# A change to a kernel

A Trainium2 kernel in Tile for eight cores. Each change is traced through the code before it is run; then its result is given, and at the end why.

## The inputs

From the reference program:

~~~python
kernel_name = 'mk_prb_d1_jaxref_r4_c24616'
~~~

The reference program's inputs, by name, type and shape, before any split over the cores:

~~~text
L0_attn_x: bfloat16 [4, 2048, 512]
L0_attn_mu_r: bfloat16 [512]
L0_attn_mu_k: bfloat16 [512]
L0_attn_mu_v: bfloat16 [512]
L0_attn_wkv_w: bfloat16 [512]
L0_attn_wkv_u: bfloat16 [512]
L0_attn_Wr: bfloat16 [512, 512]
L0_attn_Wk: bfloat16 [512, 512]
L0_attn_Wv: bfloat16 [512, 512]
L0_attn_Wo: bfloat16 [512, 512]
L0_ffn_W1: bfloat16 [2048, 512]
L0_ffn_W2: bfloat16 [512, 2048]
L0_ffn_W3: bfloat16 [2048, 512]
~~~

## The kernel

This version passes the check below.

~~~python
import numpy as np
import concourse.bass as bass
from concourse import mybir
from concourse.replica_groups import get_cc_xor_peer_info
F32 = mybir.dt.float32
BF = mybir.dt.bfloat16
AF = mybir.ActivationFunctionType
ALU = mybir.AluOpType
AX = mybir.AxisListType
ET = mybir.EngineType
T = 1024
HT = 512
GROUPS = [list(range(8))]
def input_shard_spec():
    return {
        "L0_attn_x": (("core_a", "core_b"), None, None),
        "L0_ffn_W2": (("core_a", "core_b", "hbm"), None),
    }
def _hadamard(n):
    h = np.array([[1.0]])
    while h.shape[0] < n:
        h = np.block([[h, h], [h, -h]])
    return h
def kernel(tc, ins, outs):
    import ml_dtypes
    nc = tc.nc
    V, S, G, PE = nc.vector, nc.scalar, nc.gpsimd, nc.tensor
    out = outs[0][:, :, :].flatten_outer_dims()
    x = ins["L0_attn_x"][:, :, :].flatten_outer_dims()
    pid = nc.partition_id()
    half = pid % 2
    bf = ml_dtypes.bfloat16
    ident_d = nc.inline_tensor(np.eye(128).astype(bf), name="ident_c")
    had_d = nc.inline_tensor(_hadamard(128).astype(bf), name="had_c")
    mask_d = nc.inline_tensor(np.array([[i % 2] for i in range(8)], np.float32), name="mask_c")
    fix = tc.sbuf_pool(name="fix", bufs=1)
    psum = tc.psum_pool(name="ps", bufs=1)
    with fix as fp, psum as pp, tc.manual_schedule(engines={ET.Activation, ET.DVE, ET.PE, ET.Pool}):
        def bank(name, shape=None, dt=F32):
            return pp.tile(shape or [128, 512], dt, name=name, tag="ps", bufs=6)
        def obank(name):
            return pp.tile([128, 512], F32, name=name, tag="o", bufs=2)
        w1t = fp.tile([128, 4, 2048], BF, name="w1t")
        w3t = fp.tile([128, 4, 2048], BF, name="w3t")
        w2all = fp.tile([128, 8, 1024], BF, name="w2all")
        wot = fp.tile([128, 4, 512], BF, name="wot")
        xa = fp.tile([128, 4, T], BF, name="xa")
        kf = fp.tile([128, 4, T], F32, name="kf")
        vb = fp.tile([128, 4, T], BF, name="vb")
        rs = fp.tile([128, 4, T], BF, name="rs")
        ident = fp.tile([128, 128], BF, name="ident")
        st = fp.tile([128, 12], F32, name="st")
        stall = fp.tile([128, 9, 12], F32, name="stall")
        init = fp.tile([128, 12], F32, name="init")
        wv_ = fp.tile([128, 4], BF, name="wv_")
        uv_ = fp.tile([128, 4], BF, name="uv_")
        weff = fp.tile([128, 4], F32, name="weff")
        uh = fp.tile([128, 4], F32, name="uh")
        nweff = fp.tile([128, 4], F32, name="nweff")
        mixr = [fp.tile([128, 2 * (T + 2)], BF, name=f"mixr{h}") for h in range(2)]
        wrt = fp.tile([128, 4, 512], BF, name="wrt")
        hid = {}
        pend = []
        bg = []
        def flush():
            while pend:
                pend.pop(0)()
        credit = [0.0]
        def fill(budget):
            credit[0] += budget
            while bg and credit[0] >= bg[0][0] / 2:
                c, f = bg.pop(0)
                f()
                credit[0] -= c
            if not bg:
                credit[0] = 0.0
        def mm(b, w, hf, i):
            for c in range(4):
                PE.matmul(b[:], w[:, c, i * 128 : (i + 1) * 128], xa[:, c, hf * HT : (hf + 1) * HT], start=c == 0, stop=c == 3)
        def silu(g):
            sg = fp.tile([128, HT], BF, name="sg", tag="sg", bufs=3)
            S.activation(out=sg[:], in_=g[:], func=AF.Silu)
            return sg
        def mul(hf, i, sg, u, pool):
            h = (pool or fp).tile([128, HT], BF, name="hid", tag=f"hid{hf}", bufs=16)
            V.tensor_tensor(out=h[:], in0=sg[:], in1=u[:], op=ALU.mult)
            hid[hf, i] = h
        def up(hf, i, pool=None, banks=bank):
            g, u = banks("g"), banks("u")
            mm(g, w1t, hf, i)
            mm(u, w3t, hf, i)
            sg = silu(g)
            flush()
            pend.append(lambda: mul(hf, i, sg, u, pool))
        S.preload_act_table_set("natural_log_exp_and_others")
        V.memset(stall[:, 0, 0:4], -1e38)
        V.memset(stall[:, 0, 4:8], 1.0)
        V.memset(stall[:, 0, 8:12], 0.0)
        p1 = tc.sbuf_pool(name="p1", bufs=1)
        with p1 as p:
            xt = p.tile([128, 8, 512], BF, name="xt")
            wtile = p.tile([128, 512], BF, name="wtile")
            G.memset(wtile[:], 1.0)
            xprev = p.tile([1, 512], BF, name="xprev")
            mask = p.tile([1, 1], F32, name="mask")
            had = p.tile([128, 128], BF, name="had")
            iota = p.tile([128, T], F32, name="iota")
            wkt = p.tile([128, 4, 512], BF, name="wkt")
            wvt = p.tile([128, 4, 512], BF, name="wvt")
            w2s = p.tile([128, 16, 64], BF, name="w2s")
            w2raw = p.tile([128, 16, 64], BF, name="w2raw")
            mus = p.tile([128, 3, 4], BF, name="mus")
            muf = p.tile([128, 3, 4], F32, name="muf")
            base = half * T
            def load_x(c, eng):
                eng.dma_start(
                    out=xt[:, 2 * c : 2 * c + 2, :],
                    in_=x[bass.ds(base + c * 256, 256), :].rearrange("(n p) f -> p n f", p=128),
                )
            load_x(0, nc.sync)
            load_x(1, S)
            S.dma_start(out=ident[:], in_=ident_d[:, :])
            S.dma_start(out=wv_[:], in_=ins["L0_attn_wkv_w"][:].rearrange("(k p) -> p k", p=128))
            G.dma_start(out=xprev[:], in_=x[bass.ds(half * (T - 1), 1), :])
            G.dma_start(out=mask[:], in_=mask_d[bass.ds(pid, 1), :])
            load_x(2, S)
            for m, nm in enumerate(("L0_attn_mu_k", "L0_attn_mu_v", "L0_attn_mu_r")):
                G.dma_start(out=mus[:, m, :], in_=ins[nm][:].rearrange("(k p) -> p k", p=128))
            def load_ffn(c, a=0, b=512):
                sl = slice(c * 512 + a, c * 512 + b)
                nc.sync.dma_start_transpose(out=w1t[:, :, sl], in_=ins["L0_ffn_W1"][sl, :])
                nc.sync.dma_start_transpose(out=w3t[:, :, sl], in_=ins["L0_ffn_W3"][sl, :])
            load_ffn(0, 0, 256)
            load_x(3, nc.sync)
            load_ffn(0, 256, 512)
            nc.sync.dma_start_transpose(out=wkt[:], in_=ins["L0_attn_Wk"][:, :])
            nc.sync.dma_start_transpose(out=w2raw[:], in_=ins["L0_ffn_W2"][:, :])
            nc.sync.dma_start_transpose(out=wvt[:], in_=ins["L0_attn_Wv"][:, :])
            G.dma_start(out=had[:], in_=had_d[:, :])
            G.dma_start(out=uv_[:], in_=ins["L0_attn_wkv_u"][:].rearrange("(k p) -> p k", p=128))
            for c in range(1, 4):
                load_ffn(c)
            nc.sync.dma_start_transpose(out=wrt[:], in_=ins["L0_attn_Wr"][:, :])
            nc.sync.dma_start_transpose(out=wot[:], in_=ins["L0_attn_Wo"][:, :])
            stt = p.tile([128, 8, 6], F32, name="stt")
            mv = p.tile([128, 8, 2], F32, name="mv")
            rstd = p.tile([128, 8], F32, name="rstd")
            xb = p.tile([128, 4, T + 2], BF, name="xb")
            mhalf = p.tile([128, 2], F32, name="mhalf")
            G.memset(mhalf[:], -0.5)
            G.iota(iota[:], pattern=[[-1, T]], base=T - 1, channel_multiplier=0, allow_small_or_imprecise_dtypes=True)
            pts = {}
            epst = p.tile([128, 1], F32, name="epst")
            V.memset(epst[:], 1e-5)
            def rsqrt_act(o_, v_, eps):
                S.activation(out=o_, in_=v_, func=AF.Ln, bias=eps)
                S.activation(out=o_, in_=o_, func=AF.Exp, scale=-0.5)
            def ln_stat(g):
                s2 = slice(2 * g, 2 * g + 2)
                for n in range(2 * g, 2 * g + 2):
                    V.bn_stats(out=stt[:, n, :], in_=xt[:, n, :])
                for n in range(2 * g, 2 * g + 2):
                    V.bn_aggr(out=mv[:, n, :], in_=stt[:, n, :])
                if g < 2:
                    rsqrt_act(rstd[:, s2], mv[:, s2, 1], epst[:])
                else:
                    G.tensor_scalar(out=rstd[:, s2], in0=mv[:, s2, 1], scalar1=1e-5, scalar2=None, op0=ALU.add)
                    G.tensor_tensor(out=rstd[:, s2], in0=rstd[:, s2], in1=mhalf[:], op=ALU.pow)
            def ln_norm(g):
                for n in range(2 * g, 2 * g + 2):
                    V.tensor_scalar(out=xt[:, n, :], in0=xt[:, n, :], scalar1=mv[:, n, 0:1], scalar2=rstd[:, n : n + 1], op0=ALU.subtract, op1=ALU.mult)
            def ln_tp(g):
                pt = obank("pt")[:].bitcast(BF).rearrange("p (c t) -> p c t", c=4)
                for m in range(2):
                    for c in range(4):
                        PE.transpose(pt[:, c, m * 128 : (m + 1) * 128], xt[:, 2 * g + m, c * 128 : (c + 1) * 128], ident[:])
                S.copy(out=xa[:, :, g * 256 : (g + 1) * 256], in_=pt[:])
                pts[g] = pt
            def shift(g):
                w_ = 256 if g < 3 else 255
                V.tensor_copy(out=xb[:, :, g * 256 + 1 : g * 256 + 1 + w_], in_=pts[g][:, :, 0:w_])
            sp_ = p.tile([1, 6], F32, name="sp_")
            mp_ = p.tile([1, 2], F32, name="mp_")
            rp_ = p.tile([1, 1], F32, name="rp_")
            xnp = p.tile([1, 512], BF, name="xnp")
            zt = [p.tile([128, T], F32, name=f"z{j}") for j in range(4)]
            wb = obank("warm")
            def warm(k):
                for _ in range(k):
                    PE.matmul(wb[:], wtile[:, 0:128], wtile[:], start=True, stop=True)
            def t_stat(n):
                V.bn_stats(out=stt[:, n, :], in_=xt[:, n, :])
                V.bn_aggr(out=mv[:, n, :], in_=stt[:, n, :])
                rsqrt_act(rstd[:, n : n + 1], mv[:, n, 1:2], epst[:])
            def t_norm(n):
                V.tensor_scalar(out=xt[:, n, :], in0=xt[:, n, :], scalar1=mv[:, n, 0:1], scalar2=rstd[:, n : n + 1], op0=ALU.subtract, op1=ALU.mult)
            def t_tp(n):
                pt = (obank if n < 2 else bank)("pt")[:, 0:256].bitcast(BF).rearrange("p (c t) -> p c t", c=4)
                for c in range(4):
                    PE.transpose(pt[:, c, :], xt[:, n, c * 128 : (c + 1) * 128], ident[:])
                pts[n] = pt
            def t_evac(n):
                S.copy(out=xa[:, :, n * 128 : (n + 1) * 128], in_=pts[n][:])
            def t_shift(n):
                V.tensor_copy(out=xb[:, :, n * 128 + 1 : n * 128 + 129], in_=pts[n][:])
            def mmt(b, w, i, t0, t1):
                for c in range(4):
                    PE.matmul(b[:, t0:t1], w[:, c, i * 128 : (i + 1) * 128], xa[:, c, t0:t1], start=c == 0, stop=c == 3)
            warm(18)
            t_stat(0)
            t_stat(1)
            S.activation(out=weff[:], in_=wv_[:], func=AF.Exp)
            t_norm(0)
            t_tp(0)
            t_stat(2)
            t_evac(0)
            t_norm(1)
            t_tp(1)
            t_stat(3)
            t_evac(1)
            gs = [bank("g") for _ in range(2)]
            us = [bank("u") for _ in range(2)]
            t_norm(2)
            mmt(gs[0], w1t, 0, 0, 128)
            mmt(gs[1], w1t, 1, 0, 128)
            t_tp(2)
            t_evac(2)
            t_norm(3)
            mmt(gs[0], w1t, 0, 128, 256)
            mmt(gs[1], w1t, 1, 128, 256)
            t_tp(3)
            t_evac(3)
            S.preload_act_table_set("silu_and_others")
            V.bn_stats(out=sp_[:], in_=xprev[:])
            V.bn_aggr(out=mp_[:], in_=sp_[:])
            G.tensor_scalar(out=rp_[:], in0=mp_[:, 1:2], scalar1=1e-5, scalar2=None, op0=ALU.add)
            G.tensor_tensor(out=rp_[:], in0=rp_[:], in1=mhalf[0:1, 0:1], op=ALU.pow)
            G.tensor_tensor(out=rp_[:], in0=rp_[:], in1=mask[:], op=ALU.mult)
            for n in range(3):
                t_shift(n)
            V.tensor_copy(out=muf[:], in_=mus[:])
            V.tensor_scalar(out=weff[:], in0=weff[:], scalar1=-1.0, scalar2=None, op0=ALU.mult)
            V.tensor_scalar(out=nweff[:], in0=weff[:], scalar1=-1.0, scalar2=None, op0=ALU.mult)
            V.tensor_scalar(out=xnp[:], in0=xprev[:], scalar1=mp_[:, 0:1], scalar2=rp_[:, 0:1], op0=ALU.subtract, op1=ALU.mult)
            t_shift(3)
            mmt(us[0], w3t, 0, 0, 256)
            mmt(us[1], w3t, 1, 0, 256)
            mmt(gs[0], w1t, 0, 256, 512)
            mmt(gs[1], w1t, 1, 256, 512)
            pv = obank("pv")
            pvb = pv[:, 0:4].bitcast(BF)
            for c in range(4):
                PE.transpose(pvb[:, 2 * c : 2 * c + 1], xnp[0:1, c * 128 : (c + 1) * 128], ident[0:1, 0:1])
            V.tensor_copy(out=xb[:, :, 0:1], in_=pvb.rearrange("p (c t) -> p c t", t=2)[:, :, 0:1])
            G.tensor_scalar(out=zt[2][:], in0=iota[:], scalar1=weff[:, 2:3], scalar2=None, op0=ALU.mult)
            dd = [p.tile([128, 4, HT], BF, name=f"dd{h}") for h in range(2)]
            def diff(hf):
                sl = slice(hf * HT, (hf + 1) * HT)
                V.tensor_tensor(out=dd[hf][:], in0=xa[:, :, sl], in1=xb[:, :, sl], op=ALU.subtract)
            def mix_mul(m, hf, eng, dst=None):
                t = dst if dst is not None else p.tile([128, 4, HT], BF, name="mixt", tag="mixt", bufs=3)
                for c in range(4):
                    if eng is S:
                        S.activation(out=t[:, c, :], in_=dd[hf][:, c, :], func=AF.Copy, scale=muf[:, m, c : c + 1])
                    else:
                        eng.tensor_scalar(out=t[:, c, :], in0=dd[hf][:, c, :], scalar1=muf[:, m, c : c + 1], scalar2=None, op0=ALU.mult)
                return t
            def mix_add(t, hf, eng):
                eng.tensor_tensor(out=t[:], in0=t[:], in1=xb[:, :, hf * HT : (hf + 1) * HT], op=ALU.add)
            def proj(t, w, dst, hf):
                for j in range(4):
                    b = bank("pb")
                    for c in range(4):
                        PE.matmul(b[:], w[:, c, j * 128 : (j + 1) * 128], t[:, c, :], start=c == 0, stop=c == 3)
                    S.copy(out=dst[:, j, hf * HT : (hf + 1) * HT], in_=b[:])
            nmx = p.tile([128, 4], F32, name="nmx")
            nm2 = p.tile([128, 8], F32, name="nm2")
            et = [xt[:, 2 * j : 2 * j + 2, :].rearrange("p n f -> p (n f)") for j in range(4)]
            def zadd(j, hf):
                sl = slice(hf * HT, (hf + 1) * HT)
                if j < 2:
                    V.scalar_tensor_tensor(out=zt[j][:, sl], in0=iota[:, sl], scalar=weff[:, j : j + 1], in1=kf[:, j, sl], op0=ALU.mult, op1=ALU.add)
                else:
                    G.tensor_tensor(out=zt[j][:, sl], in0=zt[j][:, sl], in1=kf[:, j, sl], op=ALU.add)
            def zred(j, hf):
                sl = slice(hf * HT, (hf + 1) * HT)
                V.tensor_reduce(out=nm2[:, 2 * j + hf : 2 * j + hf + 1], in_=zt[j][:, sl], axis=AX.X, op=ALU.max, negate=True)
            mr = [m_[:, 0:2048].rearrange("p (c t) -> p c t", c=4) for m_ in mixr]
            mmt(us[0], w3t, 0, 256, 512)
            mmt(us[1], w3t, 1, 256, 512)
            diff(0)
            mk0 = mix_mul(0, 0, V)
            mix_add(mk0, 0, V)
            for i in range(2):
                sg = silu(gs[i])
                pend.append(lambda i=i, sg=sg: mul(0, i, sg, us[i], None))
            g2, u2 = bank("g"), bank("u")
            mm(g2, w1t, 0, 2)
            mm(u2, w3t, 0, 2)
            mv0 = mix_mul(1, 0, S)
            sg2 = silu(g2)
            flush()
            pend.append(lambda: mul(0, 2, sg2, u2, None))
            ln_stat(2)
            ln_stat(3)
            flush()
            ln_norm(2)
            ln_norm(3)
            G.tensor_scalar(out=zt[3][:], in0=iota[:], scalar1=weff[:, 3:4], scalar2=None, op0=ALU.mult)
            proj(mk0, wkt, kf, 0)
            ln_tp(2)
            ln_tp(3)
            mix_add(mv0, 0, V)
            shift(2)
            shift(3)
            ta = p.tile([128, 16, 64], F32, name="ta")
            tb = p.tile([128, 16, 64], F32, name="tb")
            for q in range(2):
                b = bank("wb")
                PE.matmul(b[:], had[:], w2raw[:, 8 * q : 8 * q + 8, :].rearrange("p a d -> p (a d)"), start=True, stop=True)
                S.activation(out=ta[:, 8 * q : 8 * q + 8, :].rearrange("p a d -> p (a d)"), in_=b[:], func=AF.Copy, scale=float(1.0 / np.sqrt(2048.0)))
            bfly = []
            src, dst = ta, tb
            for lv, h in enumerate((1, 2, 4, 8)):
                d_ = w2s if lv == 3 else dst
                sv = src[:].rearrange("p (g z h) d -> p g z (h d)", z=2, h=h)
                dv = d_[:].rearrange("p (g z h) d -> p g z (h d)", z=2, h=h)
                for o_, op in ((0, ALU.add), (1, ALU.subtract)):
                    bfly.append((dv[:, :, o_, :], sv[:, :, 0, :], sv[:, :, 1, :], op))
                src, dst = d_, src
            def butterfly(k):
                for _ in range(k):
                    o_, a_, b_, op = bfly.pop(0)
                    G.tensor_tensor(out=o_, in0=a_, in1=b_, op=op)
            for j in (2, 3):
                zadd(j, 0)
            butterfly(4)
            diff(1)
            mk1 = mix_mul(0, 1, V)
            mix_add(mk1, 1, V)
            mv1 = mix_mul(1, 1, S)
            proj(mv0, wvt, vb, 0)
            mix_add(mv1, 1, V)
            proj(mk1, wkt, kf, 1)
            for j in (0, 1):
                zadd(j, 0)
                zred(j, 0)
            S.preload_act_table_set("exp_and_others")
            proj(mv1, wvt, vb, 1)
            for j in (2, 3):
                zadd(j, 1)
            butterfly(4)
            for j in range(4):
                if j < 2:
                    zadd(j, 1)
                else:
                    zred(j, 0)
                zred(j, 1)
                V.tensor_tensor(out=nmx[:, j : j + 1], in0=nm2[:, 2 * j : 2 * j + 1], in1=nm2[:, 2 * j + 1 : 2 * j + 2], op=ALU.min)
                S.activation(out=et[j], in_=zt[j][:], func=AF.Exp, bias=nmx[:, j : j + 1], accum_out=st[:, 4 + j : 5 + j])
            mix_mul(2, 0, V, mr[0])
            V.tensor_scalar(out=st[:, 0:4], in0=nmx[:], scalar1=-1.0, scalar2=None, op0=ALU.mult)
            mix_add(mr[0], 0, G)
            for j in range(4):
                V.scalar_tensor_tensor(out=et[j], in0=et[j], scalar=1.0, in1=vb[:, j, :], op0=ALU.mult, op1=ALU.mult, accum_out=st[:, 8 + j : 9 + j])
            S.preload_act_table_set("silu_and_others")
            up(0, 3)
            up(0, 4)
            mix_mul(2, 1, V, mr[1])
            mix_add(mr[1], 1, V)
            flush()
            up(0, 5, banks=obank)
            V.tensor_scalar(out=uh[:], in0=uv_[:], scalar1=0.5, scalar2=None, op0=ALU.mult)
        with tc.collective(replica_groups=GROUPS, shared_outs=[stall[:]], sems=1) as cc:
            inc = cc.remote_dma_broadcast_einops(stall[:, 1:9, :], st[:], remote_sem=cc.sems[0], repeat="R p f -> S p R f")
            cc.wait_inc(cc.sems[0], inc, acquire=[stall[:]])
        with tc.collective(replica_groups=GROUPS, shared_outs=[w2all[:]], sems=1) as cc:
            inc = cc.remote_dma_broadcast_einops(w2all[:], w2s[:].rearrange("p a d -> p (a d)"), remote_sem=cc.sems[0], repeat="R p f -> S p R f")
            cc.wait_inc(cc.sems[0], inc, acquire=[w2all[:]])
        slot = half * pid
        p2 = tc.sbuf_pool(name="p2", bufs=1, reuse_waits="tile")
        with p2 as p:
            w2v = w2all[:].rearrange("p r (a d) -> p r a d", d=64)
            PT = [p.tile([128, T + 1], F32, name=f"P{j}") for j in range(4)]
            AT = [p.tile([128, T], F32, name=f"A{j}") for j in range(4)]
            EB = [p.tile([128, T], BF, name=f"E{j}") for j in range(4)]
            AA = [mixr[j // 2][:, (j % 2) * (T + 2) : (j % 2) * (T + 2) + T + 1] for j in range(4)]
            xr = p.tile([128, 8, 512], BF, name="xr")
            o1 = [p.tile([128, 512], F32, name=f"o1_{n}") for n in range(4)]
            def upq(q, i):
                b = bank("gu")
                t0 = HT + q * 256
                for k, w in enumerate((w1t, w3t)):
                    for c in range(4):
                        PE.matmul(b[:, k * 256 : (k + 1) * 256], w[:, c, i * 128 : (i + 1) * 128], xa[:, c, t0 : t0 + 256], start=c == 0, stop=c == 3)
                sg = fp.tile([128, HT], BF, name="sg", tag="sg", bufs=3)
                S.activation(out=sg[:, 0:256], in_=b[:, 0:256], func=AF.Silu)
                flush()
                def mulq():
                    h = p.tile([128, 256], BF, name="hidq", tag="hidq", bufs=32)
                    V.tensor_tensor(out=h[:], in0=sg[:, 0:256], in1=b[:, 256:512], op=ALU.mult)
                    hid[q + 1, i] = h
                pend.append(mulq)
            def ffn_mm(o, n, stop, c0=0, c1=512):
                hf, q = (0, n) if n < 4 else ((n - 2) // 2, n % 2)
                for i in range(16):
                    PE.matmul(o[:, c0:c1], hid[hf, i][:, q * 128 : (q + 1) * 128], w2v[:, c0 // 64 : c1 // 64, i, :], start=i == 0, stop=stop and i == 15)
            def wo_mm(o, n, start, c0=0, c1=512):
                for j in range(4):
                    PE.matmul(o[:, c0:c1], rs[:, j, n * 128 : (n + 1) * 128], wot[:, j, c0:c1], start=start and j == 0, stop=j == 3)
            gath = [nc.dram_tensor(f"gath{n}", [7, 128, 512 if n < 6 else 256], BF) for n in range(10)]
            def down0(n):
                o = bank("o")
                ffn_mm(o, n, True)
                pend.append(lambda: V.tensor_tensor(out=o1[n][:], in0=o[:], in1=xr[:, n, :], op=ALU.add))
            def finish(n, k=None, c0=0, c1=512):
                k = n if k is None else k
                o = (bank if n < 2 else obank)("o")
                if n < 4:
                    wo_mm(o, n, True)
                    res = o1[n][:]
                else:
                    res = xr[:, n, c0:c1]
                    ffn_mm(o, n, False, c0, c1)
                    wo_mm(o, n, False, c0, c1)
                ob = p.tile([128, 512], BF, name="ob", tag="ob", bufs=4)
                V.tensor_tensor(out=ob[:, c0:c1], in0=o[:, c0:c1], in1=res, op=ALU.add)
                (nc.sync if n < 4 else S).dma_start(out=out[n * 128 : (n + 1) * 128, c0:c1], in_=ob[:, c0:c1])
                for arm in tc.SwitchCoreId([ET.Pool], n=128):
                    rank = arm.logical % 8
                    if rank == 0:
                        if n == 0:
                            cc.wait_entry_barrier(synchronizes=[g_[:, :, :] for g_ in gath])
                        tot = 0
                        for r in range(1, 8):
                            tot += bin(get_cc_xor_peer_info(arm.logical + r, r, node_id_4=arm.node_id_4).peer_dma_mask).count("1")
                        cc.wait_inc(cc.sems[k], tot, acquire=[gath[k][:, :, :]])
                    else:
                        peer = get_cc_xor_peer_info(arm.logical, rank, node_id_4=arm.node_id_4)
                        cc.remote_dma(
                            gath[k][rank - 1, :, :],
                            ob[:, c0:c1],
                            remote_sem=cc.sems[k],
                            pid=peer.peer_pid,
                            routing_id=peer.peer_routing_id,
                            dma_engine_mask=peer.peer_dma_mask,
                        )
            def fetch(n, k=None, c0=0, c1=512):
                k = n if k is None else k
                nc.sync.dma_start(
                    out=out.rearrange("(r n p) f -> n r p f", r=8, p=128)[n, 1:8, :, c0:c1],
                    in_=gath[k][:, :, :],
                    cond=(pid == 0),
                )
            def a_ini():
                V.tensor_copy(out=init[:], in_=stall[:, bass.ds(slot, 1), :].rearrange("p o f -> p (o f)"))
            def a_step(j):
                P = PT[j]
                V.tensor_copy(out=P[:, 0:1], in_=init[:, j : j + 1])
                V.tensor_tensor_scan(out=P[:, 1:], data0=weff[:, j : j + 1].to_broadcast([128, T]), data1=kf[:, j, :], initial=init[:, j : j + 1], op0=ALU.add, op1=ALU.max)
                G.tensor_tensor(out=kf[:, j, :], in0=kf[:, j, :], in1=P[:, 0:T], op=ALU.subtract)
            def a_min(j):
                V.tensor_scalar(out=AT[j][:], in0=kf[:, j, :], scalar1=nweff[:, j : j + 1], scalar2=0.0, op0=ALU.add, op1=ALU.max)
                V.tensor_scalar(out=PT[j][:, 0:T], in0=kf[:, j, :], scalar1=nweff[:, j : j + 1], scalar2=0.0, op0=ALU.add, op1=ALU.min)
            def a_exp(j):
                S.activation(out=AT[j][:], in_=AT[j][:], func=AF.Exp, scale=-1.0)
                S.activation(out=EB[j][:], in_=PT[j][:, 0:T], func=AF.Exp)
            def burst_a(js, hf):
                flush()
                S.preload_act_table_set("exp_and_others")
                bs = []
                for j in range(4):
                    b = obank("pr") if j >= 2 else bank("pr")
                    for c in range(4):
                        PE.matmul(b[:], wrt[:, c, j * 128 : (j + 1) * 128], mr[hf][:, c, :], start=c == 0, stop=c == 3)
                    bs.append(b)
                for n, j in enumerate(js):
                    a_exp(j)
                    for q in (2 * n, 2 * n + 1):
                        S.activation(out=rs[:, q, hf * HT : (hf + 1) * HT], in_=bs[q][:], func=AF.Tanh, scale=0.5)
                S.preload_act_table_set("silu_and_others")
            def b_bb(j):
                G.tensor_tensor(out=AA[j][:, 1:], in0=EB[j][:], in1=vb[:, j, :], op=ALU.mult)
                V.tensor_copy(out=PT[j][:, 0:1], in_=init[:, 4 + j : 5 + j])
                V.tensor_tensor_scan(out=PT[j][:, 1:], data0=AT[j][:], data1=EB[j][:], initial=init[:, 4 + j : 5 + j], op0=ALU.mult, op1=ALU.add)
            def b_aa(j):
                V.tensor_copy(out=AA[j][:, 0:1], in_=init[:, 8 + j : 9 + j])
                V.tensor_tensor_scan(out=AA[j][:, 1:], data0=AT[j][:], data1=AA[j][:, 1:], initial=init[:, 8 + j : 9 + j], op0=ALU.mult, op1=ALU.add)
            def r_aff(j):
                V.tensor_scalar(out=rs[:, j, :], in0=rs[:, j, :], scalar1=0.5, scalar2=0.5, op0=ALU.mult, op1=ALU.add)
            def burst_b():
                S.preload_act_table_set("natural_log_exp_and_others")
                for j in range(4):
                    S.activation(out=PT[j][:, 0:T], in_=PT[j][:, 0:T], func=AF.Ln)
                    S.activation(out=EB[j][:], in_=PT[j][:, 0:T], func=AF.Exp, scale=-1.0)
                    G.tensor_tensor(out=kf[:, j, :], in0=kf[:, j, :], in1=PT[j][:, 0:T], op=ALU.subtract)
                S.preload_act_table_set("silu_and_others")
            al = {}
            def c_act(j, hf):
                sl = slice(hf * HT, (hf + 1) * HT)
                S.activation(out=kf[:, j, sl], in_=kf[:, j, sl], func=AF.Tanh, bias=uh[:, j : j + 1], scale=0.5)
                al[j, hf] = p.tile([128, HT], BF, name="al", tag="al", bufs=3)
                S.activation(out=al[j, hf][:], in_=kf[:, j, sl], func=AF.Copy, scale=0.5, bias=0.5)
            def c_step(j, hf):
                sl = slice(hf * HT, (hf + 1) * HT)
                R = p.tile([128, HT], BF, name="R", tag="R", bufs=2)
                V.tensor_tensor(out=R[:], in0=AA[j][:, sl], in1=EB[j][:, sl], op=ALU.mult)
                q = p.tile([128, HT], BF, name="q", tag="q", bufs=2)
                V.tensor_tensor(out=q[:], in0=vb[:, j, sl], in1=R[:], op=ALU.subtract)
                V.tensor_tensor(out=q[:], in0=q[:], in1=al[j, hf][:], op=ALU.mult)
                V.tensor_tensor(out=q[:], in0=q[:], in1=R[:], op=ALU.add)
                V.tensor_tensor(out=rs[:, j, sl], in0=rs[:, j, sl], in1=q[:], op=ALU.mult)
            def ups(hf, i0, i1, budget=1.3):
                for i in range(i0, i1):
                    up(hf, i, p if hf else None)
                    fill(budget)
            a_ini()
            a_step(0)
            ups(0, 6, 7)
            a_step(1)
            flush()
            a_min(0)
            ups(0, 7, 8)
            a_step(2)
            flush()
            a_min(1)
            ups(0, 8, 10)
            burst_a((0, 1), 0)
            S.dma_start(out=xr[:], in_=x[bass.ds(half * T, T), :].rearrange("(n p) f -> p n f", p=128))
            a_step(3)
            a_min(2)
            for j in range(2):
                bg.append((2.3, lambda j=j: b_bb(j)))
                if j == 0:
                    bg.append((1.3, lambda: a_min(3)))
                bg.append((2.3, lambda j=j: b_aa(j)))
            ups(0, 10, 13)
            burst_a((2, 3), 1)
            for j in range(2, 4):
                bg.append((2.3, lambda j=j: b_bb(j)))
                bg.append((2.3, lambda j=j: b_aa(j)))
            ups(0, 13, 16, 1.4)
            flush()
            for n in range(4):
                down0(n)
            fill(99)
            burst_b()
            flush()
            for n in range(4):
                r_aff(n)
            todo = [(q, i) for q in range(2) for i in range(16)]
            def upqs(k, budget):
                for _ in range(k):
                    upq(*todo.pop(0))
                    fill(budget)
            for j in range(4):
                c_act(j, 0)
                bg.append((1.9, lambda j=j: c_step(j, 0)))
                upqs(2, 0.8)
            fill(99)
            upqs(4, 0)
            flush()
            with tc.collective(replica_groups=GROUPS, shared_outs=[g_[:, :, :] for g_ in gath], sems=10) as cc:
                for n in range(4):
                    finish(n)
                for n in range(4):
                    fetch(n)
                for j in range(4):
                    c_act(j, 1)
                    bg.append((1.9, lambda j=j: c_step(j, 1)))
                    upqs(3, 0.7)
                upqs(2, 0.7)
                fill(99)
                flush()
                for n in (4, 5):
                    finish(n)
                    fetch(n)
                upqs(6, 0)
                flush()
                for n, k, c0, c1 in ((6, 6, 0, 256), (6, 7, 256, 512), (7, 8, 0, 256), (7, 9, 256, 512)):
                    finish(n, k, c0, c1)
                    fetch(n, k, c0, c1)
~~~

## The check

Each version is built for the chip and then run in the instruction-level simulator with its race detector on. The run must end, and the outputs must be finite and agree with the reference within bounds. A version can fail by a data race, a semaphore race, a deadlock, NaN or inf, wrong values, a read of memory that it has not written, or a refusal by the build. The simulator fills memory that was never written with NaN and refuses most reads of bytes that still belong to an earlier tile. Tile gives a tile its slot at its first write; tiles of one tag take their slots in the order in which the code first writes them, while other ready work may be reordered; a deadlock over slots is found when the kernel is built. The race detector takes semaphore waits and drains, with what follows from them, as order. Queue order serves between TensorE's matmuls and transposes, except in the row-tile case below; on another engine it does not order a compute instruction's write after an earlier compute instruction's read, whatever the distance. It also counts as data races, when nothing orders them, two engines on one PSUM bank and 32-partition quadrant, reads included; two matmuls from different row tiles of one tiling mode into one bank and quadrant; and two Pool instructions in which different Q7 cores both read or both write the same 16 partitions, the cores being counted from each operand's start partition. A wait on an engine's compute instruction covers its earlier compute instructions. Most reads of SBUF or PSUM bytes last written under another tensor's name are refused, padding included.

## Change 1, to the kernel above

~~~diff
--- before.py
+++ after.py
@@ -27,8 +27,6 @@
     V, S, G, PE = nc.vector, nc.scalar, nc.gpsimd, nc.tensor
     out = outs[0][:, :, :].flatten_outer_dims()
     x = ins["L0_attn_x"][:, :, :].flatten_outer_dims()
-    pid = nc.partition_id()
-    half = pid % 2
     bf = ml_dtypes.bfloat16
     ident_d = nc.inline_tensor(np.eye(128).astype(bf), name="ident_c")
     had_d = nc.inline_tensor(_hadamard(128).astype(bf), name="had_c")
@@ -92,13 +90,15 @@
             sg = silu(g)
             flush()
             pend.append(lambda: mul(hf, i, sg, u, pool))
-        S.preload_act_table_set("natural_log_exp_and_others")
         V.memset(stall[:, 0, 0:4], -1e38)
         V.memset(stall[:, 0, 4:8], 1.0)
         V.memset(stall[:, 0, 8:12], 0.0)
         p1 = tc.sbuf_pool(name="p1", bufs=1)
         with p1 as p:
             xt = p.tile([128, 8, 512], BF, name="xt")
+            xt0 = p.tile([128, 2, 512], BF, name="xt0")
+            nc.sync.dma_start(out=xt0[:], in_=x.rearrange("(h n p) f -> n p h f", p=128, h=2)[0])
+            nc.sync.dma_start(out=ident[:], in_=ident_d[:, :])
             wtile = p.tile([128, 512], BF, name="wtile")
             G.memset(wtile[:], 1.0)
             xprev = p.tile([1, 512], BF, name="xprev")
@@ -111,15 +111,17 @@
             w2raw = p.tile([128, 16, 64], BF, name="w2raw")
             mus = p.tile([128, 3, 4], BF, name="mus")
             muf = p.tile([128, 3, 4], F32, name="muf")
+            pid = nc.partition_id()
+            half = pid % 2
+            S.preload_act_table_set("natural_log_exp_and_others")
             base = half * T
             def load_x(c, eng):
                 eng.dma_start(
                     out=xt[:, 2 * c : 2 * c + 2, :],
                     in_=x[bass.ds(base + c * 256, 256), :].rearrange("(n p) f -> p n f", p=128),
                 )
-            load_x(0, nc.sync)
+            S.dma_start(out=xt[:, 1, :], in_=x[bass.ds(base + 128, 128), :])
             load_x(1, S)
-            S.dma_start(out=ident[:], in_=ident_d[:, :])
             S.dma_start(out=wv_[:], in_=ins["L0_attn_wkv_w"][:].rearrange("(k p) -> p k", p=128))
             G.dma_start(out=xprev[:], in_=x[bass.ds(half * (T - 1), 1), :])
             G.dma_start(out=mask[:], in_=mask_d[bass.ds(pid, 1), :])
@@ -188,12 +190,14 @@
             def warm(k):
                 for _ in range(k):
                     PE.matmul(wb[:], wtile[:, 0:128], wtile[:], start=True, stop=True)
+            def xin(n):
+                return xt0[:, bass.ds(half, 1), :].rearrange("p o f -> p (o f)") if n == 0 else xt[:, n, :]
             def t_stat(n):
-                V.bn_stats(out=stt[:, n, :], in_=xt[:, n, :])
+                V.bn_stats(out=stt[:, n, :], in_=xin(n))
                 V.bn_aggr(out=mv[:, n, :], in_=stt[:, n, :])
                 rsqrt_act(rstd[:, n : n + 1], mv[:, n, 1:2], epst[:])
             def t_norm(n):
-                V.tensor_scalar(out=xt[:, n, :], in0=xt[:, n, :], scalar1=mv[:, n, 0:1], scalar2=rstd[:, n : n + 1], op0=ALU.subtract, op1=ALU.mult)
+                V.tensor_scalar(out=xt[:, n, :], in0=xin(n), scalar1=mv[:, n, 0:1], scalar2=rstd[:, n : n + 1], op0=ALU.subtract, op1=ALU.mult)
             def t_tp(n):
                 pt = (obank if n < 2 else bank)("pt")[:, 0:256].bitcast(BF).rearrange("p (c t) -> p c t", c=4)
                 for c in range(4):
@@ -206,7 +210,7 @@
             def mmt(b, w, i, t0, t1):
                 for c in range(4):
                     PE.matmul(b[:, t0:t1], w[:, c, i * 128 : (i + 1) * 128], xa[:, c, t0:t1], start=c == 0, stop=c == 3)
-            warm(18)
+            warm(15)
             t_stat(0)
             t_stat(1)
             S.activation(out=weff[:], in_=wv_[:], func=AF.Exp)
@@ -267,6 +271,9 @@
                 return t
             def mix_add(t, hf, eng):
                 eng.tensor_tensor(out=t[:], in0=t[:], in1=xb[:, :, hf * HT : (hf + 1) * HT], op=ALU.add)
+            def add_c(t, hf, cs):
+                for c in cs:
+                    G.tensor_tensor(out=t[:, c, :], in0=t[:, c, :], in1=xb[:, c, hf * HT : (hf + 1) * HT], op=ALU.add)
             def proj(t, w, dst, hf):
                 for j in range(4):
                     b = bank("pb")
@@ -297,20 +304,26 @@
             g2, u2 = bank("g"), bank("u")
             mm(g2, w1t, 0, 2)
             mm(u2, w3t, 0, 2)
+            sg2 = silu(g2)
+            g3, u3 = obank("g"), obank("u")
+            mm(g3, w1t, 0, 3)
+            mm(u3, w3t, 0, 3)
             mv0 = mix_mul(1, 0, S)
-            sg2 = silu(g2)
-            flush()
-            pend.append(lambda: mul(0, 2, sg2, u2, None))
+            sg3 = silu(g3)
+            flush()
+            mul(0, 2, sg2, u2, None)
+            add_c(mv0, 0, (0, 1))
             ln_stat(2)
+            add_c(mv0, 0, (2,))
             ln_stat(3)
-            flush()
+            add_c(mv0, 0, (3,))
+            mul(0, 3, sg3, u3, None)
             ln_norm(2)
             ln_norm(3)
             G.tensor_scalar(out=zt[3][:], in0=iota[:], scalar1=weff[:, 3:4], scalar2=None, op0=ALU.mult)
             proj(mk0, wkt, kf, 0)
             ln_tp(2)
             ln_tp(3)
-            mix_add(mv0, 0, V)
             shift(2)
             shift(3)
             ta = p.tile([128, 16, 64], F32, name="ta")
@@ -338,8 +351,8 @@
             diff(1)
             mk1 = mix_mul(0, 1, V)
             mix_add(mk1, 1, V)
+            proj(mv0, wvt, vb, 0)
             mv1 = mix_mul(1, 1, S)
-            proj(mv0, wvt, vb, 0)
             mix_add(mv1, 1, V)
             proj(mk1, wkt, kf, 1)
             for j in (0, 1):
@@ -364,12 +377,12 @@
             for j in range(4):
                 V.scalar_tensor_tensor(out=et[j], in0=et[j], scalar=1.0, in1=vb[:, j, :], op0=ALU.mult, op1=ALU.mult, accum_out=st[:, 8 + j : 9 + j])
             S.preload_act_table_set("silu_and_others")
-            up(0, 3)
             up(0, 4)
+            up(0, 5)
             mix_mul(2, 1, V, mr[1])
             mix_add(mr[1], 1, V)
             flush()
-            up(0, 5, banks=obank)
+            up(0, 6, banks=obank)
             V.tensor_scalar(out=uh[:], in0=uv_[:], scalar1=0.5, scalar2=None, op0=ALU.mult)
         with tc.collective(replica_groups=GROUPS, shared_outs=[stall[:]], sems=1) as cc:
             inc = cc.remote_dma_broadcast_einops(stall[:, 1:9, :], st[:], remote_sem=cc.sems[0], repeat="R p f -> S p R f")
@@ -516,15 +529,15 @@
                     fill(budget)
             a_ini()
             a_step(0)
-            ups(0, 6, 7)
+            ups(0, 7, 8)
             a_step(1)
             flush()
             a_min(0)
-            ups(0, 7, 8)
+            ups(0, 8, 9)
             a_step(2)
             flush()
             a_min(1)
-            ups(0, 8, 10)
+            ups(0, 9, 12)
             burst_a((0, 1), 0)
             S.dma_start(out=xr[:], in_=x[bass.ds(half * T, T), :].rearrange("(n p) f -> p n f", p=128))
             a_step(3)
@@ -534,12 +547,12 @@
                 if j == 0:
                     bg.append((1.3, lambda: a_min(3)))
                 bg.append((2.3, lambda j=j: b_aa(j)))
-            ups(0, 10, 13)
+            ups(0, 12, 14, 1.9)
             burst_a((2, 3), 1)
             for j in range(2, 4):
                 bg.append((2.3, lambda j=j: b_bb(j)))
                 bg.append((2.3, lambda j=j: b_aa(j)))
-            ups(0, 13, 16, 1.4)
+            ups(0, 14, 16, 1.4)
             flush()
             for n in range(4):
                 down0(n)
~~~

### Trace

1. Hunks in order.
 - `pid` and `half` move from the top of the kernel to a point inside p1.
 - The first table preload moves after them.
 - New tile `xt0` [128, 2, 512] BF in p1, loaded on sync. `ident` moves to sync.
 - `load_x(0, nc.sync)` becomes a load of `xt[:, 1, :]` alone.
 - `xin(n)` gives `t_stat` and `t_norm` their source. Warm matmuls go from 18 to 15.
 - `add_c` (Pool) replaces the Vector `mix_add(mv0, 0, V)`.
 - FFN block 3 moves early with `g3, u3` in tag "o" and `sg3` in tag "sg". The flush moves.
 - `proj(mv0…)` goes before `mv1`.
 - `up` and `ups` indices shift, and one budget changes to 1.9.

2. Use of `pid` and `half` before definition. Between the old and new places stand memsets, tile calls, the `xt0` load and the `ident` load; none names `half` or `pid`. First uses are `base = half * T` and the loads after it. The later `slot = half * pid` and `cond=(pid == 0)` sit in the same function, so the names are still bound. The printed lines do not show what `partition_id()` emits inside `manual_schedule`.

3. Does `xt0` hold the right rows? x is sliced at `half * T + c * 256`, up to row 2048, so x has 2048 rows. `"(h n p) f -> n p h f"` with h=2, p=128 gives n=8, and `[0]` gives element (p, h) = row h·1024 + p, shape [128, 2, 512], matching the tile. `xt0[:, bass.ds(half, 1), :]` is then rows base to base+127, exactly the old `xt[:, 0, :]`. The run-time offset is along the free dimension, the form `a_ini` uses on Vector with `stall`, and dim 0 keeps the partitions.

4. Who writes `xt[:, 0, :]` now? `t_norm(0)` writes it from `xin(0)` before `t_tp(0)` transposes it. `t_stat(0)` also reads `xin(0)`. `xt[:, 1, :]` comes from `x[bass.ds(base + 128, 128), :]`, and n=2..7 from `load_x(1..3)`. `ln_stat` and `ln_norm` are called only with g=2, 3, so they touch n=4..7. `et[0]` overwrites columns already written. No unwritten byte is read.

5. Space. p1 was near its size, so it is summed with 32-byte padding: xt 8192, xt0 2048, wtile 1024, xprev 1024, mask 32, had 256, iota 4096, wkt and wvt 8192, w2s and w2raw 4096, mus and muf 96, stt, mv and rstd 288, xb 8224, mhalf and epst 64, sp_, mp_ and rp_ 96, xnp 1024, zt 16384, dd 8192, mixt 12288, nmx and nm2 64, ta and tb 8192. The total is 83872. p2, unchanged, holds PT 16512, AT 16384, EB 8192, xr 8192, o1 8192, hidq 16384, ob 4096, al 3072, R and q 4096, in all 85120. Both sit above the same `fix`, and the larger one fits, so p1 fits.

6. Tag "o", two slots. First writes run: wb (A), pt0 (B), pt1 (A after the warm matmuls), pv (B after `t_evac(0)` and `t_shift(0)`), g3 (A after `t_evac(1)` and `t_shift(1)`), u3 (B after the copy of `pvb` to xb), pt(2) of `ln_tp` (after `silu(g3)`), pt(3) (after `mul(0, 3, sg3, u3, None)`). Does the release of g3 or u3 need `ln_tp`? No: `silu(g3)` precedes it on ScalarE, and `mul(0, 3…)` stands before `ln_norm(2)` on Vector. No cycle.

7. Tag "sg", three slots. sg0, sg1, sg2 are written, then `sg3 = silu(g3)` is written before the `flush()` that emits `mul(0, 0…)`, the last reader of sg0. So the fourth tile's first write is coded ahead of the read that frees its slot. Is this a deadlock? ScalarE stops at `silu(g3)` until `mul(0, 0)` ends. That Vector instruction needs sg0 (written earlier on ScalarE), us[0] (matmuls earlier than g3 on TensorE) and the Vector work before it: `diff(0)`, `mix_mul(0, 0, V)`, `mix_add(mk0, 0, V)`. None needs sg3, nor ScalarE work after it. `mul` allocates `hid0`, with 16 slots and none taken. The release follows all accessors, and the write order within the tag is kept, so a schedule exists as each engine keeps its own order. What is left is whether the builder accepts a slot freed by a later-coded reader on another engine; first-write slotting says it may.

8. Tag "ps", six slots: gs0, gs1, pt2, pt3, us0, us1, then g2 and u2 on pt2's and pt3's slots after `t_evac` and `t_shift`. `proj(mk0)` takes four more, freed by `silu(gs[i])` and `mul(0, 0)`, `mul(0, 1)`. ScalarE reaches the `S.copy` of proj after `silu(g3)`, which step 7 shows can start. No cycle.

9. `add_c(mv0, …)` on Pool: BF operands, all SBUF, [128, 512], so legal. It reads `mv0` written by `S.activation`, and `xb[:, c, 0:512]` written by `t_shift(0..3)` and the column 0 copy, all coded earlier. Calls (0,1), (2,), (3,) cover c=0..3 once each. `shift(2)` writes from column 513, so it is disjoint. All start at partition 0, so each Q7 core keeps its own partitions. The first reader of the sum, `proj(mv0, wvt, vb, 0)`, is coded later and gets Tile's semaphores.

10. Tag "mixt", three slots: mk0, mv0, mk1, then mv1. mv1 needs mk0 free, by `proj(mk0…)`, coded earlier. `proj(mv0)` needs nothing from mv1, so its ScalarE copies coming first cannot block it.

11. FFN indices: 0, 1, 2, 3, then up 4, 5, 6, then ups 7, 8, 9–11, 12–13, 14–15. Sixteen hid0 tiles, each once. `ffn_mm` finds every key. The pending `mul(0, 6)` is flushed in `up(0, 7)`, its tiles in `fp` and PSUM, so closing p1 does not touch them.

12. Does the changed budget still emit `a_min(3)` before `burst_a((2, 3), 1)` runs `a_exp(3)`? bg is bb0 2.3, a_min 1.3, aa0, bb1, aa1. Trip i=12: credit 1.9 ≥ 1.15, so bb0 runs, leaving −0.4, below 0.65. Trip i=13: 1.5 ≥ 0.65, so `a_min(3)` runs, leaving 0.2. It is emitted in time. Then i=14: 1.6, aa0, −0.7. i=15: 0.7, nothing. `fill(99)` drains bb1 through aa3 before `burst_b()`. `b_bb(2)` writes mixr[1] only after the burst that reads `mr[1]`.

13. The preload of `natural_log_exp_and_others` still precedes the first Ln. All `dma_start_transpose` stay on sync, so the one-stream rule the Trainium skill gives for transposes holds. `ident` on sync is a plain load, with Tile's wait before `PE.transpose`.

14. Weighing: rows, keys, space and the credit arithmetic all come out right. The riskiest new access is the write of `sg3` into sg0's slot, closed by `mul(0, 0)` depending on nothing behind it. A lesser doubt is `partition_id()` inside the manual schedule. The forecast is a pass; if it fails, a slot deadlock at build is likeliest.

Verdict before the run: it passes the check (chance of passing: 86 in 100).

### Result

The version passed the check.

## Why change 1 passed

A near version read memory that it had not written, or went out of bounds:

~~~text
concourse.bass_interp.WorkerFailure: Worker process crashed during simulation: 1 (exit code 1), 2 (exit code 1), 3 (exit code 1), 4 (exit code 1), 5 (exit code 1), 6 (exit code 1), 7 (exit code 1), 8 (exit code 1)
Worker 1 raised RuntimeError: Attempt to read data for sbuf tensor A3_644 (id: 83) accessed memory that's potentially conflicting with
- w2raw_141 (line 111, id: 36)
- mus_142 (line 112, id: 37)
- muf_143 (line 113, id: 38)
- stt_179 (line 147, 
~~~

From that version to this one:

~~~diff
--- before.py
+++ after.py
@@ -548,5 +548,5 @@
                     bg.append((1.3, lambda: a_min(3)))
                 bg.append((2.3, lambda j=j: b_aa(j)))
-            ups(0, 12, 14)
+            ups(0, 12, 14, 1.9)
             burst_a((2, 3), 1)
             for j in range(2, 4):
~~~

The easiest break is the write of `AT[3]`. `a_min(3)` is not coded in place: it waits in `bg` with cost 1.3 behind `b_bb(0)` at 2.3, and `fill` pops an entry only when credit reaches half its cost. `burst_a((2, 3), 1)` then calls `a_exp(3)`, which reads `AT[3]`.

The change cuts `ups(0, 10, 13)`, three trips, to `ups(0, 12, 14, 1.9)`, two. At 1.9 the first trip pops `b_bb(0)` (1.9 ≥ 1.15, leaving −0.4). The second reaches 1.5 ≥ 0.65 and pops `a_min(3)`, so the write is coded before the read.

The near version has `ups(0, 12, 14)` at the default `budget=1.3`. Credit goes 1.3, then −1.0, then 0.3, below 0.65, and `a_min(3)` stays queued. The message names the read of `A3_644` over earlier tiles such as `w2raw_141`, `mus_142` and `stt_179`, all p1 tiles. The code gives the emission order; the check's rule on bytes of an earlier tile decides the refusal. The earlier kernel was protected by its third trip: 1.3, 0.3, 1.6, enough for `a_min(3)`.

On a chip. No chip run of this version is shown, and a pass in the simulator leaves that open.

The trace in hindsight. Step 12 decided the case: it asks whether the 1.9 budget emits `a_min(3)` before `a_exp(3)`, and its credits 1.9, −0.4, 1.5, 0.2, then 1.6, −0.7, 0.7 recount correctly. Step 5's totals 83872 and 85120 also recount.

Step 8's "on pt2's and pt3's slots" is a guess at the builder's choice of free slot. Step 2 leaves `partition_id()` open, and step 7 leaves open a slot freed by a later-coded reader; the pass settles that both are accepted here. Step 14 ranks `sg3` as riskiest, while the near version shows the budget was the narrow place; a slot deadlock did not occur.

To carry over. When a change alters the trip count or budget of a loop that drains a credit queue, rerun the credits by hand and check that each queued first write is emitted before the code that reads its tile.
